# A change to a kernel

A Trainium2 kernel in Tile for eight cores. Each change is traced through the code before it is run; then its result is given, and at the end why.

## The inputs

From the reference program:

~~~python
kernel_name = 'mk_xattn_seq_d2_seqx_r8_557a71'
~~~

The reference program's inputs, by name, type and shape, before any split over the cores:

~~~text
x: bfloat16 [2, 512, 160]
ctx_2048: bfloat16 [2, 154, 256]
fside_S_0: bfloat16 [512]
L0_xattn_W_q: bfloat16 [160, 160]
L0_xattn_W_k: bfloat16 [256, 160]
L0_xattn_W_v: bfloat16 [256, 160]
L0_xattn_W_k_ip: bfloat16 [256, 160]
L0_xattn_W_v_ip: bfloat16 [256, 160]
L0_xattn_W_out: bfloat16 [160, 160]
L0_xattn_b_out: bfloat16 [160]
L1_xattn_a1_wq: bfloat16 [160, 1280]
L1_xattn_a1_wk: bfloat16 [160, 1280]
L1_xattn_a1_wv: bfloat16 [160, 1280]
L1_xattn_a1_wo: bfloat16 [1280, 160]
L1_xattn_a1_bo: bfloat16 [160]
L1_xattn_a2_wq: bfloat16 [160, 1280]
L1_xattn_a2_wk: bfloat16 [256, 1280]
L1_xattn_a2_wv: bfloat16 [256, 1280]
L1_xattn_a2_wo: bfloat16 [1280, 160]
L1_xattn_a2_bo: bfloat16 [160]
L1_xattn_ff_w1: bfloat16 [160, 1280]
L1_xattn_ff_b1: bfloat16 [1280]
L1_xattn_ff_w2: bfloat16 [640, 160]
L1_xattn_ff_b2: bfloat16 [160]
L1_xattn_ln1_g: bfloat16 [160]
L1_xattn_ln1_b: bfloat16 [160]
L1_xattn_ln2_g: bfloat16 [160]
L1_xattn_ln2_b: bfloat16 [160]
L1_xattn_ln3_g: bfloat16 [160]
L1_xattn_ln3_b: bfloat16 [160]
~~~

## The kernel

This version passes the check below. Parts that the changes do not touch are left out, as marked.

~~~python
import math
import concourse.bass as bass
from concourse import mybir
BF = mybir.dt.bfloat16
F32 = mybir.dt.float32
ACTF = mybir.ActivationFunctionType
ALU = mybir.AluOpType
AX = mybir.AxisListType
GROUPS = [list(range(8))]
# ... lines 10 to 15 stand in the diff
        "x": ("core_a", grp, None),
        "ctx_2048": ("core_a", None, None),
        "fside_S_0": (grp,),
        "L1_xattn_a1_wq": (None, grp),
# ... lines 20 to 23 left out
class Kernel:
    def __init__(self, tc, ins, outs, pool, psum):
        self.tc, self.nc, self.ins, self.out = tc, tc.nc, ins, outs[0]
        self.pool, self.psum = pool, psum
        self.run_pool = None
        self.t = {}
    def sb(self, name, shape, dtype=BF):
        t = (self.run_pool or self.pool).tile(list(shape), dtype, name=name)
        self.t[name] = t
        return t
    def big(self):
        return self.psum.tile([128, 1024], F32, name="big", tag="big", bufs=2)
    def sm(self, dtype=F32):
        n = 512 if dtype == F32 else 1024
        return self.psum.tile([128, n], dtype, name="sm", tag="sm", bufs=2)
    def pre(self):
        return self.psum.tile([128, 512], F32, name="pre", tag="pre", bufs=1)
    def after(self, inst, earlier):
        self.tc.add_manual_dep(inst.ins, earlier.ins.name,
                               mybir.DependencyInfo(mybir.DependencyClass.NoSync, mybir.DependencyReason.SCHED_ONLY),
                               reason="engine order")
    def warm(self, n, src):
        ps = self.pre()
        for _ in range(n):
            self.nc.tensor.matmul(ps[:], self.t["fill"][:, 0:128], src, start=True, stop=True)
    def acc(self):
        return self.psum.tile([128, 512], F32, name="acc", tag="acc", bufs=1)
    def acopy(self, out, in_):
        self.nc.scalar.copy(out, in_)
    def vcopy(self, out, in_):
        self.nc.vector.tensor_copy(out=out, in_=in_)
    def gcopy(self, out, in_):
        self.nc.gpsimd.tensor_copy(out=out, in_=in_)
    def rsqrt(self, out, in_, scale, half_ln, eps=None):
        kw = {} if eps is None else dict(bias=eps)
        self.nc.scalar.activation(out=out, in_=in_, func=ACTF.Ln, scale=scale, **kw)
        self.nc.scalar.activation(out=out, in_=out, func=ACTF.Exp, scale=-0.5, bias=half_ln)
    def load(self):
        nc, sb = self.nc, self.sb
        I = lambda n: self.ins[n]
        L0 = lambda n: self.ins["L0_xattn_" + n]
        L1 = lambda n: self.ins["L1_xattn_" + n]
        k80 = lambda ap: ap.rearrange("(p k) n -> p k n", p=80)
        e128 = lambda ap: ap.rearrange("(p k) n -> p k n", p=128)
        k128 = lambda ap: ap.rearrange("(k p) n -> p k n", p=128)
        def ld(eng, name, shape, src):
            t = sb(name, shape)
            eng.dma_start(out=t[:], in_=src)
        sp, act, g = nc.sync, nc.scalar, nc.gpsimd
        ld(sp, "ctx", [77, 2, 256], I("ctx_2048")[0].rearrange("(k p) e -> p k e", p=77))
        ld(act, "x", [128, 160], I("x")[0])
        ld(sp, "W_k", [128, 2, 160], e128(L0("W_k")[:, :]))
        ld(act, "W_q", [80, 2, 160], k80(L0("W_q")[:, :]))
        ld(sp, "W_v", [128, 2, 160], e128(L0("W_v")[:, :]))
        ld(act, "W_k_ip", [128, 2, 160], e128(L0("W_k_ip")[:, :]))
        nc.scalar.preload_act_table_set("natural_log_exp_and_others")
        ld(sp, "W_v_ip", [128, 2, 160], e128(L0("W_v_ip")[:, :]))
        ld(sp, "W_out", [80, 2, 160], k80(L0("W_out")[:, :]))
        for nm in ("wq", "wk"):
            t = sb("a1_" + nm, [80, 2, 384])
            sp.dma_start(out=t[:, :, 0:320], in_=k80(L1("a1_" + nm)[:, :]))
        ld(sp, "a1_wv", [80, 2, 320], k80(L1("a1_wv")[:, :]))
        ld(sp, "a2_wk", [128, 2, 1280], e128(L1("a2_wk")[:, :]))
        ld(sp, "a2_wv", [128, 2, 1280], e128(L1("a2_wv")[:, :]))
        t = sb("a1_wo", [128, 3, 160])
        sp.dma_start(out=t[:, 0:2, :], in_=k128(L1("a1_wo")[0:256, :]))
        sp.dma_start(out=t[0:64, 2, :], in_=L1("a1_wo")[256:320, :])
        ld(sp, "a2_wq", [80, 2, 1280], k80(L1("a2_wq")[:, :]))
        ld(sp, "a2_wo", [128, 10, 160], k128(L1("a2_wo")[:, :]))
        t = sb("ff_w1", [81, 2, 1280])
        sp.dma_start(out=t[0:80], in_=k80(L1("ff_w1")[:, :]))
        sp.dma_start(out=t[80:81, 1, :], in_=L1("ff_b1")[:].unsqueeze(0))
        ld(sp, "ff_w2", [128, 5, 160], L1("ff_w2")[:, :].rearrange("(p m) n -> p m n", p=128))
    def load_small(self, part):
        nc, sb, t, g = self.nc, self.sb, self.t, self.nc.gpsimd
        L1 = lambda n: self.ins["L1_xattn_" + n]
        row = lambda ap: ap[:].unsqueeze(0)
        if part == 0:
            mask = sb("mask", [128, 1])
            g.dma_start(out=mask[:], in_=self.ins["fside_S_0"][:].unsqueeze(1))
            brow = sb("brow", [1, 4, 160])
            g.dma_start(out=brow[:, 0, :], in_=row(self.ins["L0_xattn_b_out"]))
        lnp = sb(f"lnp{part}", [80, 2 + 2 * part, 2])
        names = ("ln1_g", "ln1_b") if part == 0 else ("ln2_g", "ln2_b", "ln3_g", "ln3_b")
        for k, nm in enumerate(names):
            g.dma_start(out=lnp[:, k, :], in_=L1(nm)[:].rearrange("(p k) -> p k", p=80))
        if part == 1:
            for k, nm in enumerate(("a1_bo", "a2_bo", "ff_b2")):
                g.dma_start(out=t["brow"][:, k + 1, :], in_=row(L1(nm)))
    def band(self, name, shape, width, base, pattern):
# ... lines 114 to 117 left out
        g.affine_select(out=t[:], in_=t[:], compare_op=ALU.is_ge, fill=0.0, base=base, pattern=pattern,
                        channel_multiplier=1)
        g.affine_select(out=t[:], in_=t[:], compare_op=ALU.is_ge, fill=0.0, base=width - 1 - base, pattern=neg,
                        channel_multiplier=-1)
        return t
    def consts(self):
        nc, sb, g, v = self.nc, self.sb, self.nc.gpsimd, self.nc.vector
        fill = sb("fill", [128, 512])
        v.memset(fill[:], 0.0)
        self.warm(WARM0, fill[:])
        ident = sb("ident", [128, 128])
        g.memset(ident[:], 0.0)
        g.affine_select(out=ident[:], in_=ident[:], compare_op=ALU.not_equal, fill=1.0, base=0,
                        pattern=[[-1, 128]], channel_multiplier=1)
        hm = self.band("hm", [128, 16], 8, 0, [[-8, 16]])
        jm = sb("jm", [128, 4], F32)
        v.tensor_reduce(out=jm[:], in_=hm[:].rearrange("p (g j) -> p j g", j=4), axis=AX.X, op=ALU.add)
        qm4 = sb("qm4", [128, 1], F32)
        v.tensor_reduce(out=qm4[:], in_=hm[:, 0::5], axis=AX.X, op=ALU.add)
        self.band("b32", [128, 4], 32, 0, [[-32, 4]])
        self.band("b22", [128, 4], 22, 0, [[-32, 4]])
        self.band("m80", [80, 20], 4, 0, [[-4, 20]])
        self.band("b26", [128, 4], 26, 0, [[-32, 4]])
        b26f = sb("b26f", [128, 4], F32)
        v.tensor_copy(out=b26f[:], in_=self.t["b26"][:])
        t = sb("VXA", [128, 20, 13])
        v.memset(t[:, :, 8:9], 1.0)
        zrow = sb("zrow", [1, 320])
        v.memset(zrow[:], 0.0)
        ones = sb("ones", [128, 128])
        v.memset(ones[:], 1.0)
        self.eps = sb("eps", [128, 1], F32)
        v.memset(self.eps[:], 1e-5)
        self.half_ln = sb("half_ln", [128, 1], F32)
        v.memset(self.half_ln[:], 10 * math.log(2.0))
        self.shift = sb("shift", [128, 1], F32)
        v.memset(self.shift[:], -SHIFT)
    def consts_late(self):
        sb, g = self.sb, self.nc.gpsimd
        self.b4 = self.nc.partition_id() & 4
        self.maskf = sb("maskf", [128, 1], F32)
        self.gcopy(self.maskf[:], self.t["mask"][:])
        self.lnpf = sb("lnpf", [80, 6, 2], F32)
        self.gcopy(self.lnpf[:, 0:2, :], self.t["lnp0"][:])
        t = sb("V2A", [128, 20, 65])
# ... lines 163 to 168 stand in the diff
        g.memset(t[:], 0.0)
        t = sb("nT3", [81, 2, 128])
        g.memset(t[:], 1.0)
        for nm in ("a1_wq", "a1_wk"):
            self.gcopy(self.t[nm][:, :, 320:384], self.t[nm][:, :, 256:320])
        self.load_small(1)
        self.gcopy(self.lnpf[:, 2:6, :], self.t["lnp1"][:])
    def consts_safe(self):
        sb, g = self.sb, self.nc.gpsimd
        sel = sb("sel", [128, 20, 128])
        g.memset(sel[:], 0.0)
        g.affine_select(out=sel[:], in_=sel[:], compare_op=ALU.not_equal, fill=1.0, base=0,
# ... lines 181 to 183 left out
        g.affine_select(out=selB[:, 0:4], in_=selB[:, 0:4], compare_op=ALU.not_equal, fill=1.0, base=0,
                        pattern=[[-1, 4], [-4, 4], [0, 32]], channel_multiplier=1)
        g.affine_select(out=selB[:, 4], in_=selB[:, 4], compare_op=ALU.not_equal, fill=1.0, base=-16,
# ... lines 187 to 189 left out
        g.affine_select(out=selB2[:], in_=selB2[:], compare_op=ALU.not_equal, fill=1.0, base=0,
# ... lines 191 to 193 left out
    def prep0(self):
        nc, sb, t = self.nc, self.sb, self.t
        mm = nc.tensor.matmul
        ident = t["ident"]
        ps = self.sm()
        for e in range(2):
            o = ps[:, 164 * e:164 * e + 164]
            c0 = t["ctx"][:, 0, e::2]
            c1 = t["ctx"][:, 1, e::2]
            mm(o[:, 4:81], c0, ident[0:77, 0:77], start=True, stop=True)
            mm(o[:, 81:154], c1, ident[0:77, 0:73], start=True, stop=True)
            mm(o[:, 0:4], c1, ident[0:77, 73:77], start=True, stop=True)
            mm(o[:, 154:164], c1, ident[0:77, 63:73], start=True, stop=True)
        cT = sb("ctxT", [128, 2, 164])
        self.vcopy(cT[:].rearrange("p e c -> p (e c)"), ps[:, 0:328])
        KT = sb("KT", [128, 2, 164])
        psK = self.big()
        for o, w, a, b in ((0, "W_k", 4, 164), (160, "W_k_ip", 0, 4)):
            for kc in range(2):
                mm(psK[:, o:o + b - a], t[w][:, kc, 0:128], cT[:, kc, a:b], start=kc == 0, stop=kc == 1)
        for o, w, a, b in ((164, "W_k", 4, 164), (324, "W_k_ip", 0, 4)):
            for kc in range(2):
                for j in range(4):
                    mm(psK[32 * j:32 * j + 32, o:o + b - a], t[w][:, kc, 128:160], cT[:, kc, a:b],
                       start=kc == 0, stop=kc == 1)
        self.acopy(KT[:].rearrange("p a b -> p (a b)"), psK[:, 0:328])
        psQ = self.big()
        pt = self.sm(BF)
        for k in range(2):
            nc.tensor.transpose(pt[0:80, 128 * k:128 * k + 128], t["x"][:, k::2], ident[:])
        xT = sb("xT", [80, 2, 128])
        self.vcopy(xT[:].rearrange("p a b -> p (a b)"), pt[0:80, 0:256])
        for kc in range(2):
            mm(psQ[:, 0:128], t["W_q"][:, kc, 0:128], xT[:, kc, :], start=kc == 0, stop=kc == 1)
        for kc in range(2):
            for j in range(4):
                mm(psQ[32 * j:32 * j + 32, 128:256], t["W_q"][:, kc, 128:160], xT[:, kc, :],
                   start=kc == 0, stop=kc == 1)
# ... lines 232 to 237 stand in the diff
        nc.scalar.mul(QM[:, 3, :], psQ[:, 0:128], t["jm"][:, 3:4])
        nc.scalar.mul(QM4[:], psQ[:, 128:256], t["qm4"][:])
        nc.vector.tensor_tensor(out=QX[:], in0=bq(32, 128, 4), in1=bj(32, 4), op=ALU.mult)
        for nm, c in (("KI", 0), ("KI4", 1)):
            o = sb(nm, [128, 4, 4])
            nc.gpsimd.tensor_tensor(out=o[:], in0=KT[:, c, 160:164].unsqueeze(1).broadcast_to([128, 4, 4]),
                                    in1=t["b32"][:].unsqueeze(2).broadcast_to([128, 4, 4]), op=ALU.mult)
    def persistent(self, f):
# ... lines 246 to 346 stand in the diff
        mT = self.run_pool.tile([128, 128], BF, name="mT", tag="mT", bufs=1)
        self.vcopy(mT[:], ps[:, 0:128])
        return mT
    def layer_norm_T(self, ps, k, out):
        nc, sb = self.nc, self.sb
# ... lines 352 to 358 left out
        nc.vector.tensor_scalar(out=xh[:], in0=ps, scalar1=mv[:, 0:1], scalar2=rs[:], op0=ALU.subtract, op1=ALU.mult)
        pt = [self.sm(BF), self.sm(BF)]
        for kc in range(2):
            self.gate = nc.tensor.transpose(pt[kc][0:80, 0:128], xh[:, kc::2], self.t["ident"][:])
        g = lambda kc: self.lnpf[:, 2 * k, kc:kc + 1]
        b = lambda kc: self.lnpf[:, 2 * k + 1, kc:kc + 1]
        nc.vector.tensor_scalar(out=out[0:80, 0, :], in0=pt[0][0:80, 0:128], scalar1=g(0), scalar2=b(0),
                                op0=ALU.mult, op1=ALU.add)
        nc.scalar.activation(out=out[0:80, 1, :], in_=pt[1][0:80, 0:128], func=ACTF.Identity, bias=b(1), scale=g(1))
    def split_residual(self, ps, k):
        hi = self.sb(f"hi{k}", [128, 160])
        lo = self.sb(f"lo{k}", [128, 160])
        self.acopy(hi[:], ps)
        self.nc.vector.tensor_tensor(out=lo[:], in0=ps, in1=hi[:], op=ALU.subtract)
        return hi, lo
    def open_residual(self, res, bias):
        mm = self.nc.tensor.matmul
        o = self.acc()[:, 0:160]
        for n, r in enumerate(res):
            mm(o, self.t["ident"][:], r[:], start=n == 0, stop=False)
        mm(o, self.t["ones"][0:1, :], self.t["brow"][:, bias, :], start=False, stop=False)
        return o
    def head_sums(self, o, n, A, B, B4, ra, rb, rb4):
        mm = self.nc.tensor.matmul
# ... lines 383 to 390 left out
    def layer0(self, safe):
        nc, sb, t = self.nc, self.sb, self.t
        mm = nc.tensor.matmul
        scale = 8 ** -0.5
        flat = lambda a: a.rearrange("p a b -> p (a b)")
        def kt(h, a, b):
            if h < 16:
                return t["KT"][32 * (h // 4):32 * (h // 4) + 32, 0, a:b]
            return t["KT"][32 * (h - 16):32 * (h - 16) + 32, 1, a:b]
        def qm(h):
            r = slice(32 * (h // 4), 32 * (h // 4) + 32)
            return t["QM"][r, h % 4, :] if h < 16 else t["QM4"][32 * (h - 16):32 * (h - 16) + 32, :]
        if safe:
            for j in range(5):
                hs = range(j, 16, 4) if j < 4 else range(16, 20)
                qb = (self.big(), self.big())
                for g, h in enumerate(hs):
# ... lines 408 to 416 left out
        ekw = dict(func=ACTF.Exp, scale=scale)
        def scores_a(o, g):
            r = slice(32 * g, 32 * g + 32) if g < 4 else slice(0, 32)
            mm(o, t["KT"][r, g // 4, 0:128], flat(t["QM"][r] if g < 4 else t["QX"][:]), start=True, stop=not safe)
            if safe:
                for j in range(4):
                    mm(o[:, 128 * j:128 * j + 128], t["sel"][:, 4 * g + j, :], mT[:], start=False, stop=j == 3)
        def scores_b(o, hs, sel):
            for g, h in enumerate(hs):
                mm(o[32 * g:32 * g + 32, :], kt(h, 128, 160), qm(h), start=True, stop=not safe)
            if safe:
                mm(o, t["selB"][:, sel].rearrange("p a b -> p (a b)"), mT[:], start=False, stop=True)
        SA = [self.big(), self.big()]
# ... lines 430 to 435 stand in the diff
        nc.scalar.activation(out=flat(EB[:]), in_=SB[:, 0:512], **ekw)
        nc.scalar.activation(out=flat(EA[:, 8:16, :]), in_=SA[1][:], **ekw)
        S4 = self.sm()
        scores_a(S4[:], 4)
# ... lines 440 to 449 stand in the diff
        WB = sb("WB", [128, 4, 128])
        WB4 = sb("WB4", [128, 128])
        q22 = lambda g: slice(32 * g, 32 * g + 22)
        for gp in range(2):
            ps = self.big()
            ea = flat(EA[:, 8 * gp:8 * gp + 8, :])
            for k in range(2):
                g = 2 * gp + k
                o = ps[:, 512 * k:512 * k + 512]
                mm(o, GA[:, 0:128], ea[:, 512 * k:512 * k + 512], start=True, stop=False)
                mm(o, GB[q22(g), 0:128], flat(EB[q22(g), :, :]), start=False, stop=True)
            nc.vector.tensor_tensor(out=flat(WA[:, 8 * gp:8 * gp + 8, :]), in0=ps[:], in1=ea, op=ALU.mult)
        psR = self.sm()
        self.head_sums(psR, 13, EA, EB, EB4, t["VXA"], t["VXB"], t["VX4"])
        R = sb("R", [128, 20, 13], F32)
# ... lines 465 to 470 stand in the diff
        mm(S4B[:, 192:208], t["QM4"][:], flat(t["KI4"][:]), start=True, stop=True)
        ipsc = sb("ipsc", [128, 80], F32)
        nc.scalar.mul(ipsc[:], S4B[:, 128:208], 2 * scale)
        ps = self.sm()
        ea = flat(EA[:, 16:20, :])
        mm(ps[:], GA[:, 0:128], ea, start=True, stop=False)
        for j in range(4):
            mm(ps[:, 128 * j:128 * j + 128], t["GX"][:, j, :], EB4[:], start=False, stop=j == 3)
        nc.vector.tensor_tensor(out=flat(WA[:, 16:20, :]), in0=ps[:], in1=ea, op=ALU.mult)
        ps = self.sm()
        for g in range(4):
            mm(ps[32 * g:32 * g + 32, :], GA[:, 128:160], flat(EA[:, 4 * g:4 * g + 4, :]), start=True, stop=False)
        for g in range(4):
            mm(ps[32 * g:32 * g + 32, :], GB[q22(g), 128:160], flat(EB[q22(g), :, :]), start=False, stop=True)
        nc.vector.tensor_tensor(out=flat(WB[:]), in0=ps[:], in1=flat(EB[:]), op=ALU.mult)
        ps = self.sm()
        for j in range(4):
            mm(ps[32 * j:32 * j + 32, 0:128], GA[:, 128:160], EA[:, 16 + j, :], start=True, stop=False)
# ... lines 489 to 513 stand in the diff
        self.rsqrt(rn[:], ss[:], 1.0, 0.0)
        b4 = lambda a: a[:].unsqueeze(2).broadcast_to([128, 20, 4])
        v4 = lambda a: a[:].rearrange("p (h n) -> p h n", n=4)
        sem = sb("sem", [128, 80], F32)
        nc.vector.tensor_tensor(out=v4(sem), in0=R[:, :, 9:13], in1=b4(rn), op=ALU.mult)
        fu = sb("fu", [128, 80], F32)
        nc.vector.tensor_tensor(out=fu[:], in0=ipsc[:], in1=sem[:], op=ALU.add)
        if safe:
            m4 = sb("m4", [128, 20], F32)
            nc.vector.tensor_reduce(out=m4[:], in_=v4(fu), axis=AX.X, op=ALU.max)
            nc.vector.tensor_tensor(out=v4(fu), in0=v4(fu), in1=b4(m4), op=ALU.subtract)
# ... lines 525 to 529 left out
        nc.vector.reciprocal(out=r4[:], in_=s4)
        pp = sb("pp", [128, 80])
        nc.vector.scalar_tensor_tensor(out=v4(pp), in0=v4(e4), scalar=self.maskf[:], in1=b4(r4),
                                       op0=ALU.mult, op1=ALU.mult)
        pt = self.sm(BF)
        nc.tensor.transpose(pt[0:80, 0:128], pp[:], t["ident"][:])
        pT = sb("pT", [80, 128])
        self.vcopy(pT[:], pt[0:80, 0:128])
        mm(x1, pT[:], t["VW"][:], start=False, stop=True)
        return x1
    def attn1(self, safe, x1):
        nc, sb, t, tc = self.nc, self.sb, self.t, self.tc
# ... lines 542 to 555 stand in the diff
        V1 = t["V1"]
        def project(p):
            for dst, w, cp in ((KT, "a1_wk", self.vcopy), (QT, "a1_wq", self.acopy if p == 0 else self.vcopy)):
                ps = self.sm()
                for kc in range(2):
# ... lines 561 to 573 stand in the diff
            for p in range(3):
                for rt in range(4):
                    for j in range(2 if p < 2 else 1):
                        ps = self.sm()
                        r = slice(64 * j, 64 * j + 64)
                        mm(ps[:], QT[r, p, 128 * rt:128 * rt + 128], KT[r, p, :], start=True, stop=True)
                        nc.vector.tensor_reduce(out=t["mrow"][:, 4 * (2 * p + j) + rt:4 * (2 * p + j) + rt + 1],
                                                in_=ps[:], axis=AX.X, op=ALU.max, negate=True)
            mT = self.max_to_rows()
        def sub_max(o, h, r0=0, n=4):
            if safe:
                for rt in range(n):
                    mm(o[:, 128 * rt:128 * rt + 128], t["sel"][:, 4 * h + r0 + rt, :], mT[:], start=False, stop=rt == n - 1)
        E1 = sb("E1", [128, 2, 4, 2, 512])
        E4 = sb("E4", [128, 2, 2, 2, 256])
# ... lines 589 to 603 stand in the diff
                r = slice(64 * (c % 2), 64 * (c % 2) + 64)
                o = ps[:, 512 * (c % 2) + 256 * (c // 2):512 * (c % 2) + 256 * (c // 2) + 256]
                mm(o, KT[r, 2, 128 * c:128 * c + 128], QT[r, 2, 256 * rh:256 * rh + 256], start=True, stop=not safe)
                sub_max(o, 4, 2 * rh, 2)
            nc.scalar.activation(out=E4[:, rh].rearrange("p a b r -> p (a b r)"), in_=ps[:], **ekw)
        def pv(h, e, r0, n):
            ps = self.sm()
            for rt in range(n):
                for c in range(4):
                    mm(ps[:, 65 * rt:65 * rt + 65], e(c, r0 + rt), V1[:, c, h, :], start=c == 0, stop=c == 3)
            o = ps[:, 0:65 * n].rearrange("p (r d) -> p r d", d=65)
            rc = self.recs[:, 20 + 4 * h + r0:20 + 4 * h + r0 + n]
            nc.vector.reciprocal(out=rc, in_=o[:, :, 64])
            nc.vector.tensor_tensor(out=O1[:, r0:r0 + n, h, :], in0=o[:, :, 0:64],
                                    in1=rc.unsqueeze(2).broadcast_to([128, n, 64]), op=ALU.mult)
        def flip(p, r0, n, cp):
            w = 128 if p < 2 else 64
            pt = self.sm(BF)
            for rt in range(n):
                nc.tensor.transpose(pt[0:w, 128 * rt:128 * rt + 128],
                                    O1[:, r0 + rt, 2 * p:2 * p + w // 64, :].rearrange("p h d -> p (h d)"), t["ident"][:])
            cp(O1T[0:w, p, 128 * r0:128 * r0 + 128 * n], pt[0:w, 0:128 * n])
        def out_proj(ps, q, p):
            w = 128 if p < 2 else 64
            for k in range(2):
# ... lines 629 to 653 stand in the diff
        for q in range(2):
            mm(W[q][:, 0:320], t["zrow"][:, 0:128], t["zrow"][:], start=True, stop=False)
            for p in range(2):
                out_proj(W[q], q, p)
        for q in range(2):
            pv(4, lambda c, rt: E4[:, q, c % 2, c // 2, 128 * (rt - 2 * q):128 * (rt - 2 * q) + 128], 2 * q, 2)
            flip(2, 2 * q, 2, self.vcopy if q else self.acopy)
# ... lines 661 to 673 stand in the diff
        return x2
    def attn2(self, safe, x2):
        nc, sb, t = self.nc, self.sb, self.t
        mm = nc.tensor.matmul
        nT = sb("nT2", [80, 2, 128])
        self.layer_norm_T(x2, 1, nT)
        res = self.split_residual(x2, 1)
        QT = sb("QT2", [128, 10, 128])
        KT, V2A, V2B = t["KT2"], t["V2A"], t["V2B"]
        for q in range(3):
            pr = range(4 * q, min(10, 4 * q + 4))
            ps = self.sm()
            for n, p in enumerate(pr):
# ... lines 687 to 689 left out
            (self.acopy if q % 2 else self.vcopy)(
                QT[:, 4 * q:4 * q + len(pr), :].rearrange("p a b -> p (a b)"), ps[:, 0:128 * len(pr)])
        if safe:
            for p in range(10):
                ps = self.big()
                for j in range(2):
                    r = slice(64 * j, 64 * j + 64)
                    mm(ps[:, 512 * j:512 * j + 154], QT[r, p, :], KT[r, p, 0:154], start=True, stop=True)
# ... lines 698 to 703 left out
        ekw = dict(func=ACTF.Exp, scale=0.125, **({} if safe else dict(bias=self.shift[:])))
        for k, (p0, n) in enumerate(((0, 4), (4, 4), (8, 2))):
            ps = self.big()
            for p in range(p0, p0 + n):
                for j in range(2):
                    r = slice(64 * j, 64 * j + 64)
                    o = ps[:, 512 * j + 128 * (p - p0):512 * j + 128 * (p - p0) + 128]
                    mm(o, KT[r, p, 0:128], QT[r, p, :], start=True, stop=not safe)
                    if safe:
                        mm(o, t["sel"][:, 2 * p + j, :], mT[:], start=False, stop=True)
            nc.scalar.activation(out=EA[:, :, p0:p0 + n, :].rearrange("p j i r -> p j (i r)"),
                                 in_=ps[:].rearrange("p (a b) -> p a b", a=2)[:, :, 0:128 * n], **ekw)
            b0, nb = p0 // 2, n // 2
            ps = self.sm()
            for i in range(b0, b0 + nb):
                o = ps[:, 128 * (i - b0):128 * (i - b0) + 128]
                for k in range(4):
                    r = slice(64 * (k % 2), 64 * (k % 2) + 64)
                    mm(o[32 * k:32 * k + 32, :], KT[r, 2 * i + k // 2, 128:160], QT[r, 2 * i + k // 2, :],
                       start=True, stop=not safe)
                if safe:
                    mm(o, t["selB2"][:, i].rearrange("p a b -> p (a b)"), mT[:], start=False, stop=True)
            nc.scalar.activation(out=EB[:, b0:b0 + nb, :].rearrange("p i r -> p (i r)"), in_=ps[:, 0:128 * nb], **ekw)
        O2 = sb("O2", [128, 20, 64])
        O2T = sb("O2T", [128, 10, 128])
        x3 = self.open_residual(res, 2)
        for i in range(5):
            ps = self.sm()
            mm(ps[:, 0:260], EB[:, i, :], V2B[:, i].rearrange("p a b -> p (a b)"), start=True, stop=False)
            for k in range(4):
                h = 4 * i + k
                mm(ps[:, 65 * k:65 * k + 65], EA[:, h % 2, h // 2, :], V2A[:, h, :], start=False, stop=k == 3)
            pv = ps[:, 0:260].rearrange("p (r d) -> p r d", d=65)
            rc = self.recs[:, 40 + 4 * i:44 + 4 * i]
            nc.vector.reciprocal(out=rc, in_=pv[:, :, 64])
            nc.vector.tensor_tensor(out=O2[:, 4 * i:4 * i + 4, :], in0=pv[:, :, 0:64],
                                    in1=rc.unsqueeze(2).broadcast_to([128, 4, 64]), op=ALU.mult)
            pt = self.sm(BF)
# ... lines 742 to 749 left out
    def ffn(self, x3):
        nc, sb, t, tc = self.nc, self.sb, self.t, self.tc
        mm = nc.tensor.matmul
        nT = t["nT3"]
        self.layer_norm_T(x3, 2, nT)
        res = self.split_residual(x3, 2)
        h = []
        for part in (1, 0):
            ps = self.big()
# ... lines 759 to 766 left out
        for c in (slice(0, 384), slice(384, 640)):
            nc.scalar.activation(out=gl[:, c], in_=h[0][:, c], func=ACTF.Gelu)
            nc.vector.tensor_tensor(out=act[:, c], in0=h[1][:, c], in1=gl[:, c], op=ALU.mult)
        x4 = self.open_residual(res, 3)
# ... lines 771 to 773 left out
        self.vcopy(ob[:], x4)
        allo = sb("allo", [128, 1280])
        with tc.collective(replica_groups=GROUPS, shared_outs=[allo[:]], sems=1) as cc:
            (recv,) = cc.sems
            inc = cc.remote_dma_broadcast_einops(allo[:], ob[:], remote_sem=recv,
                                                 repeat="R (a b) f -> S (R a) (b f)", sizes=dict(b=8))
            cc.wait_inc(recv, inc, acquire=[allo[:]])
        nc.sync.dma_start(out=self.out[:, :, :].flatten().rearrange("(p f) -> p f", p=128), in_=allo[:])
    def check(self):
        nc, sb, t, tc = self.nc, self.sb, self.t, self.tc
# ... lines 784 to 788 left out
        ps = self.sm()
        nc.tensor.matmul(ps[:, 0:80], t["ones"][:], good[:], start=True, stop=True)
# ... lines 791 to 793 left out
        nc.vector.tensor_scalar(out=bad[:], in0=low[:].broadcast_to([128, 2]), scalar1=127.5, scalar2=None,
                                op0=ALU.is_lt)
        bads = sb("bads", [128, 8, 2])
        with tc.collective(replica_groups=GROUPS, shared_outs=[bads[:]], sems=1) as cc:
            (recv,) = cc.sems
            inc = cc.remote_dma_broadcast_einops(bads[:], bad[:], remote_sem=recv, repeat="R p f -> S p R f")
# ... lines 800 to 802 left out
    def run(self, safe):
        x1 = self.layer0(safe)
        x2 = self.attn1(safe, x1)
        x3 = self.attn2(safe, x2)
        if not safe:
            self.check()
        self.ffn(x3)
def kernel(tc, ins, outs):
    nc = tc.nc
# ... lines 812 to 823 stand in the diff
                k.consts_safe()
                k.run(True)
~~~

## The check

Each version is built for the chip and then run in the instruction-level simulator with its race detector on. The run must end, and the outputs must be finite and agree with the reference within bounds. A version can fail by a data race, a semaphore race, a deadlock, NaN or inf, wrong values, a read of memory that it has not written, or a refusal by the build. The simulator fills memory that was never written with NaN and refuses most reads of bytes that still belong to an earlier tile. Tile gives a tile its slot at its first write; tiles of one tag take their slots in the order in which the code first writes them, while other ready work may be reordered; a deadlock over slots is found when the kernel is built.

## Change 1, to the kernel above

~~~diff
--- before.py
+++ after.py
@@ -10,6 +10,7 @@
 SHIFT = 30.0
 DEN_LIMIT = 1e28
 WARM0 = 6
+IDLE_A2A = 6
 def input_shard_spec():
     grp = ("core_b", "hbm")
     return {
@@ -163,6 +164,7 @@
         g.memset(t[:, :, 64:65], 1.0)
         t = sb("V2B", [128, 5, 4, 65])
         self.gcopy(t[:, :, :, 64:65], self.t["b26"][:].unsqueeze(1).unsqueeze(3).broadcast_to([128, 5, 4, 1]))
+        sb("KT2", [128, 10, 160])
         t = sb("V1", [128, 4, 5, 65])
         g.memset(t[:, :, :, 64:65], 1.0)
         t = sb("a2a_in", [128, 8, 160])
@@ -232,6 +234,7 @@
         QM = sb("QM", [128, 4, 128])
         QM4 = sb("QM4", [128, 128])
         QX = sb("QX", [32, 4, 128])
+        self.gram()
         bq = lambda P, c, n: psQ[0:P, c:c + 128].unsqueeze(1).broadcast_to([P, n, 128])
         bj = lambda P, n: t["jm"][0:P, 0:n].unsqueeze(2).broadcast_to([P, n, 128])
         nc.vector.tensor_tensor(out=QM[:, 0:3, :], in0=bq(128, 0, 3), in1=bj(128, 3), op=ALU.mult)
@@ -246,101 +249,123 @@
         run_pool, self.run_pool = self.run_pool, None
         f()
         self.run_pool = run_pool
-    def prep0b(self):
+    def gram(self):
+        nc, sb, t = self.nc, self.sb, self.t
+        mm = nc.tensor.matmul
+        cT = t["ctxT"]
+        self.psG = ps = self.pre()
+        for kc in range(2):
+            mm(ps[:, 0:164], cT[:, kc, 4:132], cT[:, kc, :], start=kc == 0, stop=kc == 1)
+        for kc in range(2):
+            for j in range(4):
+                mm(ps[32 * j:32 * j + 32, 164:328], cT[:, kc, 132:164], cT[:, kc, :], start=kc == 0, stop=kc == 1)
+        sq = sb("sq", [128, 2, 4])
+        nc.vector.tensor_tensor(out=sq[:], in0=cT[:, :, 0:4], in1=cT[:, :, 0:4], op=ALU.mult)
+        for kc in range(2):
+            mm(ps[:, 328:332], t["ones"][:], sq[:, kc, :], start=kc == 0, stop=kc == 1)
+    def gram_evac(self):
+        nc, sb, t, ps = self.nc, self.sb, self.t, self.psG
+        G = sb("G", [128, 2, 164])
+        self.vcopy(G[:].rearrange("p a b -> p (a b)"), ps[:, 0:328])
+        t["GA"], t["GB"] = G[:, 0, 4:164], G[:, 1, 4:164]
+        inv = sb("inv", [128, 4], F32)
+        nc.vector.tensor_scalar(out=inv[:], in0=ps[:, 328:332], scalar1=1e-24, scalar2=None, op0=ALU.max)
+        GX = sb("GX", [128, 4, 128])
+        nc.gpsimd.tensor_tensor(out=GX[:], in0=G[:, 1, 4:132].unsqueeze(1).broadcast_to([128, 4, 128]),
+                                in1=t["b22"][:].unsqueeze(2).broadcast_to([128, 4, 128]), op=ALU.mult)
+    def values0(self):
         nc, sb, t = self.nc, self.sb, self.t
         mm = nc.tensor.matmul
         cT = t["ctxT"]
         ps = self.pre()
         for kc in range(2):
-            mm(ps[:, 0:164], cT[:, kc, 4:132], cT[:, kc, :], start=kc == 0, stop=kc == 1)
+            mm(ps[:, 0:160], cT[:, kc, 4:132], t["W_v"][:, kc, :], start=kc == 0, stop=kc == 1)
         for kc in range(2):
             for j in range(4):
-                mm(ps[32 * j:32 * j + 32, 164:328], cT[:, kc, 132:164], cT[:, kc, :], start=kc == 0, stop=kc == 1)
-        sq = sb("sq", [128, 2, 4])
-        nc.vector.tensor_tensor(out=sq[:], in0=cT[:, :, 0:4], in1=cT[:, :, 0:4], op=ALU.mult)
-        for kc in range(2):
-            mm(ps[:, 328:332], t["ones"][:], sq[:, kc, :], start=kc == 0, stop=kc == 1)
-        GA = sb("GA", [128, 160])
-        self.acopy(GA[:], ps[:, 4:164])
-        GB = sb("GB", [128, 160])
-        self.acopy(GB[:], ps[:, 168:328])
-        GX = sb("GX", [128, 4, 128])
-        nc.gpsimd.tensor_tensor(out=GX[:], in0=GB[:, 0:128].unsqueeze(1).broadcast_to([128, 4, 128]),
-                                in1=t["b22"][:].unsqueeze(2).broadcast_to([128, 4, 128]), op=ALU.mult)
-        inv = sb("inv", [128, 4], F32)
-        nc.vector.tensor_scalar(out=inv[:], in0=ps[:, 328:332], scalar1=1e-24, scalar2=None, op0=ALU.max)
+                mm(ps[32 * j:32 * j + 32, 160:320], cT[:, kc, 132:164], t["W_v"][:, kc, :], start=kc == 0, stop=kc == 1)
+        for k in range(2):
+            for kc in range(2):
+                mm(ps[0:80, 320 + 4 * k:324 + 4 * k], t["W_v_ip"][:, kc, k::2], cT[:, kc, 0:4],
+                   start=kc == 0, stop=kc == 1)
+        return ps
+    def values0_evac(self, ps):
+        nc, sb, t, g = self.nc, self.sb, self.t, self.nc.gpsimd
+        inv, G = t["inv"], t["G"]
         self.rsqrt(inv[:], inv[:], 2.0 ** 20, self.half_ln[:])
         VXA = t["VXA"]
+        vb = sb("vb", [128, 168])
+        self.acopy(VXA[:, :, 0:8], ps[:, 0:160].rearrange("p (h d) -> p h d", d=8))
+        self.acopy(vb[:], ps[:, 160:328])
         VXB = sb("VXB", [128, 4, 4, 13])
         VX4 = sb("VX4", [128, 4, 13])
+        tipB = sb("tipB", [128, 4])
+        nc.vector.tensor_tensor(out=tipB[:], in0=G[:, 1, 0:4], in1=inv[:], op=ALU.mult)
+        nc.vector.tensor_tensor(out=VXA[:, :, 9:13], in0=G[:, 0, 0:4].unsqueeze(1).broadcast_to([128, 20, 4]),
+                                in1=inv[:].unsqueeze(1).broadcast_to([128, 20, 4]), op=ALU.mult)
         b22 = t["b22"]
-        nc.vector.tensor_tensor(out=VXA[:, :, 9:13], in0=ps[:, 0:4].unsqueeze(1).broadcast_to([128, 20, 4]),
-                                in1=inv[:].unsqueeze(1).broadcast_to([128, 20, 4]), op=ALU.mult)
-        tipB = sb("tipB", [128, 4])
-        nc.vector.tensor_tensor(out=tipB[:], in0=ps[:, 164:168], in1=inv[:], op=ALU.mult)
         bm = lambda n: b22[:].unsqueeze(2).unsqueeze(3).broadcast_to([128, 4, 4, n])
         b4 = lambda n: b22[:].unsqueeze(2).broadcast_to([128, 4, n])
+        v = vb[:, 0:160].rearrange("p (g j d) -> p g j d", j=4, d=8)
         self.gcopy(VXB[:, :, :, 8:9], bm(1))
         self.gcopy(VX4[:, :, 8:9], b4(1))
-        tb = tipB[:].unsqueeze(1).broadcast_to([128, 4, 4])
-        nc.gpsimd.tensor_tensor(out=VX4[:, :, 9:13], in0=tb, in1=b4(4), op=ALU.mult)
+        g.tensor_tensor(out=VX4[:, :, 0:8], in0=v[:, 4], in1=b4(8), op=ALU.mult)
+        g.tensor_tensor(out=VXB[:, :, :, 0:8], in0=v[:, 0:4], in1=bm(8), op=ALU.mult)
+        g.tensor_tensor(out=VX4[:, :, 9:13], in0=tipB[:].unsqueeze(1).broadcast_to([128, 4, 4]), in1=b4(4), op=ALU.mult)
         for j in range(4):
             self.gcopy(VXB[:, :, j, 9:13], VX4[:, :, 9:13])
+        vd = sb("vd", [80, 2, 20, 4])
+        for k in range(2):
+            g.tensor_tensor(out=vd[:, k], in0=vb[0:80, 160 + 4 * k:164 + 4 * k].unsqueeze(1).broadcast_to([80, 20, 4]),
+                            in1=t["m80"][:].unsqueeze(2).broadcast_to([80, 20, 4]), op=ALU.mult)
+    def ip_out(self):
+        nc, sb, t = self.nc, self.sb, self.t
         ps = self.pre()
-        for kc in range(2):
-            mm(ps[:, 0:160], cT[:, kc, 4:132], t["W_v"][:, kc, :], start=kc == 0, stop=kc == 1)
-        for kc in range(2):
-            for j in range(4):
-                mm(ps[32 * j:32 * j + 32, 160:320], cT[:, kc, 132:164], t["W_v"][:, kc, :], start=kc == 0, stop=kc == 1)
-        self.acopy(VXA[:, :, 0:8], ps[:, 0:160].rearrange("p (h d) -> p h d", d=8))
-        v = ps[:, 160:320].rearrange("p (g j d) -> p g j d", j=4, d=8)
-        nc.vector.tensor_tensor(out=VXB[:, :, :, 0:8], in0=v[:, 0:4], in1=bm(8), op=ALU.mult)
-        nc.vector.tensor_tensor(out=VX4[:, :, 0:8], in0=v[:, 4], in1=b4(8), op=ALU.mult)
-    def prep0c(self):
-        nc, sb, t = self.nc, self.sb, self.t
+        for k in range(2):
+            nc.tensor.matmul(ps[0:80, 0:160], t["vd"][:, k].rearrange("p h n -> p (h n)"), t["W_out"][:, k, :],
+                             start=k == 0, stop=k == 1)
+        VW = sb("VW", [80, 160])
+        self.acopy(VW[:], ps[0:80, 0:160])
+    def prep2(self):
+        nc, t = self.nc, self.t
         mm = nc.tensor.matmul
         cT = t["ctxT"]
-        ps = self.pre()
-        for k in range(2):
-            for kc in range(2):
-                mm(ps[0:80, 4 * k:4 * k + 4], t["W_v_ip"][:, kc, k::2], cT[:, kc, 0:4], start=kc == 0, stop=kc == 1)
-        vd = sb("vd", [80, 2, 20, 4])
-        for k in range(2):
-            nc.vector.tensor_tensor(out=vd[:, k], in0=ps[0:80, 4 * k:4 * k + 4].unsqueeze(1).broadcast_to([80, 20, 4]),
-                                    in1=t["m80"][:].unsqueeze(2).broadcast_to([80, 20, 4]), op=ALU.mult)
-        for k in range(2):
-            mm(ps[0:80, 8:168], vd[:, k].rearrange("p h n -> p (h n)"), t["W_out"][:, k, :], start=k == 0, stop=k == 1)
-        VW = sb("VW", [80, 160])
-        self.acopy(VW[:], ps[0:80, 8:168])
-    def prep2(self, gate):
-        nc, sb, t = self.nc, self.sb, self.t
-        mm = nc.tensor.matmul
-        cT = t["ctxT"]
-        KT2 = sb("KT2", [128, 10, 160])
+        KT2 = t["KT2"]
         for q in range(4):
             ps = self.pre()
-            ps_p = range(3 * q, min(10, 3 * q + 3))
-            for n, p in enumerate(ps_p):
+            pr = range(3 * q, min(10, 3 * q + 3))
+            for n, p in enumerate(pr):
                 for kc in range(2):
-                    m = mm(ps[:, 160 * n:160 * n + 160], t["a2_wk"][:, kc, 128 * p:128 * p + 128], cT[:, kc, 0:160],
-                           start=kc == 0, stop=kc == 1)
-                    if p == 0:
-                        self.after(m, gate)
-            self.vcopy(KT2[:, 3 * q:3 * q + len(ps_p), :].rearrange("p a b -> p (a b)"), ps[:, 0:160 * len(ps_p)])
+                    mm(ps[:, 160 * n:160 * n + 160], t["a2_wk"][:, kc, 128 * p:128 * p + 128], cT[:, kc, 0:160],
+                       start=kc == 0, stop=kc == 1)
+            yield
+            self.bg_copy(KT2[:, 3 * q:3 * q + len(pr), :].rearrange("p a b -> p (a b)"), ps[:, 0:160 * len(pr)])
+            yield
         for c0, n in ((0, 512), (512, 512), (1024, 256)):
             ps = self.pre()
             for kc in range(2):
                 mm(ps[:, 0:n], cT[:, kc, 0:128], t["a2_wv"][:, kc, c0:c0 + n], start=kc == 0, stop=kc == 1)
-            self.vcopy(t["V2A"][:, c0 // 64:(c0 + n) // 64, 0:64], ps[:, 0:n].rearrange("p (h d) -> p h d", d=64))
+            yield
+            self.bg_copy(t["V2A"][:, c0 // 64:(c0 + n) // 64, 0:64], ps[:, 0:n].rearrange("p (h d) -> p h d", d=64))
+            yield
             ps = self.pre()
             for kc in range(2):
                 for j in range(4):
                     mm(ps[32 * j:32 * j + 32, 0:n], cT[:, kc, 128:160], t["a2_wv"][:, kc, c0:c0 + n],
                        start=kc == 0, stop=kc == 1)
+            yield
             i0, ni = c0 // 256, n // 256
             nc.vector.tensor_tensor(out=t["V2B"][:, i0:i0 + ni, :, 0:64],
                                     in0=ps[:, 0:n].rearrange("p (i k d) -> p i k d", k=4, d=64),
                                     in1=t["b26"][:].unsqueeze(1).unsqueeze(3).broadcast_to([128, ni, 4, 64]), op=ALU.mult)
+            yield
+    def bg(self, n, copy=None):
+        if self.fast:
+            self.bg_copy = copy or self.vcopy
+            for _ in range(n):
+                next(self.background, None)
+    def idle(self, n, src=None):
+        if self.fast:
+            self.warm(n, self.t["fill"][:] if src is None else src)
     def max_to_rows(self):
         ps = self.sm(BF)
         self.nc.tensor.transpose(ps[:, 0:128], self.t["mrow"][:], self.t["ident"][:])
@@ -430,6 +455,8 @@
         for g in range(4):
             scores_a(SA[g // 2][:, 512 * (g % 2):512 * (g % 2) + 512], g)
         nc.scalar.activation(out=flat(EA[:, 0:8, :]), in_=SA[0][:], **ekw)
+        if not safe:
+            self.persistent(self.gram_evac)
         SB = self.sm()
         for j in range(4):
             scores_b(SB[:, 128 * j:128 * j + 128], range(j, 16, 4), j)
@@ -440,10 +467,11 @@
         nc.scalar.activation(out=flat(EA[:, 16:20, :]), in_=S4[:], **ekw)
         S4B = self.acc()
         scores_b(S4B[:, 0:128], range(16, 20), 4)
+        if not safe:
+            psV = self.values0()
         nc.scalar.activation(out=EB4[:], in_=S4B[:, 0:128], **ekw)
         if not safe:
-            self.persistent(self.prep0b)
-            self.persistent(self.prep0c)
+            self.persistent(lambda: self.values0_evac(psV))
             self.persistent(self.consts_late)
         GA, GB = t["GA"], t["GB"]
         WA = sb("WA", [128, 20, 128])
@@ -465,6 +493,11 @@
         self.acopy(R[:].rearrange("p h d -> p (h d)"), psR[:, 0:260])
         den2 = self.recs[:, 0:20]
         nc.gpsimd.tensor_tensor(out=den2, in0=R[:, :, 8], in1=R[:, :, 8], op=ALU.mult)
+        rec = sb("rec", [128, 20], F32)
+        nc.vector.reciprocal(out=rec[:], in_=R[:, :, 8])
+        text = sb("text", [128, 160])
+        nc.gpsimd.tensor_tensor(out=text[:].rearrange("p (h d) -> p h d", d=8), in0=R[:, :, 0:8],
+                                in1=rec[:].unsqueeze(2).broadcast_to([128, 20, 8]), op=ALU.mult)
         for j in range(4):
             mm(S4B[:, 128:192].rearrange("p (g j n) -> p g j n", j=4, n=4)[:, :, j, :], t["QM"][:, j, :], t["KI"][:],
                start=True, stop=True)
@@ -489,25 +522,23 @@
         for j in range(4):
             mm(ps[32 * j:32 * j + 32, 0:128], GB[q22(j), 128:160], EB4[q22(j), :], start=False, stop=True)
         nc.vector.tensor_tensor(out=WB4[:], in0=ps[:, 0:128], in1=EB4[:], op=ALU.mult)
+        x1 = self.acc()[:, 0:160]
+        mm(x1, t["ident"][:], t["x"][:], start=True, stop=False)
+        mm(x1, t["ones"][0:1, :], t["brow"][:, 0, :], start=False, stop=False)
+        if not safe:
+            self.persistent(self.ip_out)
+        pt = self.sm(BF)
+        for kc in range(2):
+            nc.tensor.transpose(pt[0:80, 128 * kc:128 * kc + 128], text[:, kc::2], t["ident"][:])
+        tT = sb("tT", [80, 2, 128])
+        self.acopy(tT[:].rearrange("p a b -> p (a b)"), pt[0:80, 0:256])
+        for kc in range(2):
+            mm(x1, tT[:, kc, :], t["W_out"][:, kc, :], start=False, stop=False)
+        self.bg(2, self.acopy)
         ones = t["ones"][:, 0:20].unsqueeze(2)
         b22 = t["b22"][:].unsqueeze(2)
         psN = self.sm()
         self.head_sums(psN, 1, WA, WB, WB4, ones, b22.unsqueeze(2).broadcast_to([128, 4, 4, 1]), b22)
-        rec = sb("rec", [128, 20], F32)
-        nc.vector.reciprocal(out=rec[:], in_=R[:, :, 8])
-        text = sb("text", [128, 160])
-        nc.gpsimd.tensor_tensor(out=text[:].rearrange("p (h d) -> p h d", d=8), in0=R[:, :, 0:8],
-                                in1=rec[:].unsqueeze(2).broadcast_to([128, 20, 8]), op=ALU.mult)
-        x1 = self.acc()[:, 0:160]
-        mm(x1, t["ident"][:], t["x"][:], start=True, stop=False)
-        mm(x1, t["ones"][0:1, :], t["brow"][:, 0, :], start=False, stop=False)
-        pt = self.sm(BF)
-        for kc in range(2):
-            nc.tensor.transpose(pt[0:80, 128 * kc:128 * kc + 128], text[:, kc::2], t["ident"][:])
-        tT = sb("tT", [80, 2, 128])
-        self.acopy(tT[:].rearrange("p a b -> p (a b)"), pt[0:80, 0:256])
-        for kc in range(2):
-            mm(x1, tT[:, kc, :], t["W_out"][:, kc, :], start=False, stop=False)
         ss = sb("ss", [128, 20], F32)
         nc.vector.scalar_tensor_tensor(out=ss[:], in0=den2, scalar=1e-24, in1=psN[:, 0:20], op0=ALU.mult, op1=ALU.max)
         rn = sb("rn", [128, 20], F32)
@@ -542,14 +573,14 @@
         mm = nc.tensor.matmul
         nT = sb("nT1", [80, 2, 128])
         self.layer_norm_T(x1, 0, nT)
-        gate = self.gate
         every = sb("every", [80, 8, 256])
         with tc.collective(replica_groups=GROUPS, shared_outs=[every[:]], sems=1) as cc:
             (recv,) = cc.sems
             inc = cc.remote_dma_broadcast_einops(every[:], nT[:].rearrange("p a b -> p (a b)"), remote_sem=recv,
                                                  repeat="R p f -> S p R f")
+            res = self.split_residual(x1, 0)
+            self.bg(6)
             cc.wait_inc(recv, inc, acquire=[every[:]])
-        res = self.split_residual(x1, 0)
         ev = every[:, bass.ds(self.b4, 4), :]
         KT = sb("KT1", [128, 3, 512])
         QT = sb("QT1", [128, 3, 512])
@@ -561,13 +592,12 @@
                     mm(ps[:].rearrange("p (s r) -> p s r", s=4), t[w][:, kc, 128 * p:128 * p + 128],
                        ev[:, :, 128 * kc:128 * kc + 128], start=kc == 0, stop=kc == 1)
                 cp(dst[:, p, :], ps[:])
-        def values():
-            for c in range(4):
-                ps = self.sm()
-                e1 = every[:, bass.ds(self.b4 + c, 1), :].rearrange("p a f -> p (a f)")
-                for kc in range(2):
-                    mm(ps[:, 0:320], e1[:, 128 * kc:128 * kc + 128], t["a1_wv"][:, kc, :], start=kc == 0, stop=kc == 1)
-                self.vcopy(V1[:, c, :, 0:64], ps[:, 0:320].rearrange("p (h d) -> p h d", d=64))
+        def values(c):
+            ps = self.sm()
+            e1 = every[:, bass.ds(self.b4 + c, 1), :].rearrange("p a f -> p (a f)")
+            for kc in range(2):
+                mm(ps[:, 0:320], e1[:, 128 * kc:128 * kc + 128], t["a1_wv"][:, kc, :], start=kc == 0, stop=kc == 1)
+            self.vcopy(V1[:, c, :, 0:64], ps[:, 0:320].rearrange("p (h d) -> p h d", d=64))
         if safe:
             for p in range(3):
                 project(p)
@@ -589,15 +619,14 @@
         O1 = sb("O1", [128, 4, 5, 64])
         O1T = sb("O1T", [128, 3, 512])
         ekw = dict(func=ACTF.Exp, scale=0.125, **({} if safe else dict(bias=self.shift[:])))
-        def scores(p):
-            for c in range(4):
-                ps = self.big()
-                for j in range(2):
-                    r = slice(64 * j, 64 * j + 64)
-                    mm(ps[:, 512 * j:512 * j + 512], KT[r, p, 128 * c:128 * c + 128], QT[r, p, :],
-                       start=True, stop=not safe)
-                    sub_max(ps[:, 512 * j:512 * j + 512], 2 * p + j)
-                nc.scalar.activation(out=E1[:, p, c].rearrange("p j r -> p (j r)"), in_=ps[:], **ekw)
+        def scores(p, c):
+            ps = self.big()
+            for j in range(2):
+                r = slice(64 * j, 64 * j + 64)
+                mm(ps[:, 512 * j:512 * j + 512], KT[r, p, 128 * c:128 * c + 128], QT[r, p, :],
+                   start=True, stop=not safe)
+                sub_max(ps[:, 512 * j:512 * j + 512], 2 * p + j)
+            nc.scalar.activation(out=E1[:, p, c].rearrange("p j r -> p (j r)"), in_=ps[:], **ekw)
         def scores_last(rh):
             ps = self.big()
             for c in range(4):
@@ -629,25 +658,36 @@
                 rt = 2 * q + k
                 mm(ps[:, 160 * k:160 * k + 160], O1T[0:w, p, 128 * rt:128 * rt + 128], t["a1_wo"][0:w, p, :],
                    start=False, stop=k == 1 and p == 2)
+        pv0 = lambda p, j: pv(2 * p + j, lambda c, rt: E1[:, p, c, j, 128 * rt:128 * rt + 128], 0, 4)
         if not safe:
             project(0)
-        scores(0)
+        scores(0, 0)
+        scores(0, 1)
         if not safe:
             project(1)
-        values()
+        scores(0, 2)
+        values(0)
+        values(1)
+        scores(0, 3)
+        values(2)
+        values(3)
+        scores(1, 0)
+        pv0(0, 0)
+        scores(1, 1)
+        pv0(0, 1)
+        scores(1, 2)
         if not safe:
             project(2)
-        scores(1)
-        for j in range(2):
-            pv(j, lambda c, rt: E1[:, 0, c, j, 128 * rt:128 * rt + 128], 0, 4)
         flip(0, 0, 4, self.vcopy)
+        scores(1, 3)
+        self.bg(4)
         scores_last(0)
+        self.bg(2)
+        pv0(1, 0)
         scores_last(1)
-        for j in range(2):
-            pv(2 + j, lambda c, rt: E1[:, 1, c, j, 128 * rt:128 * rt + 128], 0, 4)
+        pv0(1, 1)
+        self.bg(2)
         flip(1, 0, 4, self.vcopy)
-        if not safe:
-            self.persistent(lambda: self.prep2(gate))
         a2a_in = t["a2a_in"]
         Wt = self.big()
         W = [Wt[:, 512 * q:512 * q + 512] for q in range(2)]
@@ -661,13 +701,15 @@
             out_proj(W[q], q, 2)
             (self.vcopy if q == 0 else self.acopy)(a2a_in[:, bass.ds(self.b4 + 2 * q, 2), :],
                                                    W[q][:, 0:320].rearrange("p (k f) -> p k f", k=2))
+        self.bg(100)
         a2a_out = sb("a2a_out", [128, 8, 160])
         with tc.collective(replica_groups=GROUPS, shared_outs=[a2a_out[:]], sems=1) as cc:
             (recv,) = cc.sems
             inc = cc.remote_dma_broadcast_einops(a2a_out[:], a2a_in[:], remote_sem=recv,
                                                  rearrange="R p S f -> S p R f")
+            x2 = self.open_residual(res, 1)
+            self.idle(IDLE_A2A)
             cc.wait_inc(recv, inc, acquire=[a2a_out[:]])
-        x2 = self.open_residual(res, 1)
         for s in range(4):
             mm(x2, t["ident"][:], a2a_out[:, bass.ds(self.b4 + s, 1), :].rearrange("p a f -> p (a f)"),
                start=False, stop=s == 3)
@@ -812,12 +854,16 @@
     with tc.sbuf_pool(name="sbuf", bufs=1) as pool, tc.psum_pool(name="ps", bufs=1) as psum:
         k = Kernel(tc, ins, outs, pool, psum)
         k.recs = pool.tile([128, 80], F32, name="recs")
-        k.consts()
-        k.load()
-        k.prep0()
-        k.load_small(0)
-        with tc.sbuf_pool(name="fast", bufs=1) as k.run_pool:
+        k.fast = True
+        with tc.sbuf_pool(name="fast", bufs=1) as run_pool, tc.manual_schedule():
+            k.load()
+            k.consts()
+            k.load_small(0)
+            k.prep0()
+            k.background = k.prep2()
+            k.run_pool = run_pool
             k.run(False)
+            k.fast = False
             flag = nc.values_load(k.flag[0:1, 0:1], min_val=0, max_val=1)
         with tc.If(flag > 0):
             with tc.sbuf_pool(name="safe", bufs=1) as k.run_pool:
~~~

### Trace

1. Hunks in diff order.
 - `IDLE_A2A = 6`: a constant.
 - `consts_late`: names `KT2` [128,10,160] with no write.
 - `prep0`: calls `gram()` between the psQ matmuls and the QM products. It uses tag "pre" (1 buffer), `sq` and `ones`.
 - `prep0b/prep0c` become `gram`, `gram_evac` (G, GA, GB, inv, GX), `values0`, `values0_evac` (vb, VXA, VXB, VX4, tipB, vd) and `ip_out` (VW).
 - `prep2` becomes a generator with `bg` and `idle`.
 - `layer0`: new call sites; `rec`/`text` and the x1 opening move earlier.
 - `attn1`: residual split and `bg(6)` sit inside the first collective; `values(c)` and `scores(p,c)` are split and interleaved; x2 opens inside the second collective, with `idle`.
 - `kernel`: `tc.manual_schedule()`, load before consts, fast pool opened first.

2. Does the one "pre" slot ever need a release that is written later? The order is: warm in `consts` (no reader), then `gram` (psG). `gram_evac` reads `ps[:, 0:328]` and `ps[:, 328:332]`, and only afterwards does `values0` call `self.pre()`. psV is read by two `acopy` calls in `values0_evac`; `ip_out` takes the slot later and empties it with `self.acopy(VW[:], ps[0:80, 0:160])`; `bg(2)` comes after. No reader of an old tile stands behind the first write of the next.

3. Generator count: q=0..3 give 2 yields each, 8 in all; three value chunks give 4 yields each, 12 in all; 20 together. Calls: 2 (q=0 matmul and copy), 6 (q=1..3), 4 (chunk 0 whole), 2 (chunk 512 part A), 2 (part B), 100 (the last chunk). Every pause leaves an even number taken, so "pre" is always evacuated when other code resumes. `idle` follows `bg(100)`. The last chunk has c0=1024, n=256: heads 16..20, and V2B index 4, in range. `for _ in range(n): next(self.background, None)` tolerates exhaustion.

4. Who writes KT2 before `attn2`? `self.bg_copy(KT2[:, 3 * q:3 * q + len(pr), :]...)` covers 0:3, 3:6, 6:9 and 9:10. `sb` under `persistent` puts it in the main pool, so the safe run finds it as well. The generator body first runs at `self.bg(2, ...)`, after `self.persistent(self.consts_late)`, so `t["KT2"]` exists. Closed.

5. G against the old GA/GB: psG columns 0:164 become G[:,0], and 164:328 become G[:,1]. `G[:, 0, 4:164]` is old `ps[:, 4:164]`; `G[:, 1, 4:164]` is old `ps[:, 168:328]`. tipB's `G[:, 1, 0:4]` is `ps[:, 164:168]`. Are all bytes of `ps[:, 0:328]` written? The first group has 128 output partitions over 0:164; the second covers 32*j for j=0..3 over 164:328. All are written, and 328:332 come from `ones` [128,128], also over 128 partitions.

6. Accumulation bits in `gram` and `values0`: the Trainium skill's PSUM page says a first matmul clears bits over the bank on the quadrants it writes. In `gram`, columns 0:164 finish before the j loop; kc=0 opens quadrants 0..3 and kc=1 adds, one group per quadrant. In `values0` the three areas also run one after another. No open group is cleared.

7. Is every byte of psV that is read also written? Writes in `values0`:
 - `mm(ps[:, 0:160], ...)`: 128 partitions.
 - `mm(ps[32 * j:32 * j + 32, 160:320], ...)`: j=0..3, 128 partitions.
 - `mm(ps[0:80, 320 + 4 * k:324 + 4 * k], t["W_v_ip"][:, kc, k::2], ...)`: k=0 gives 320:324, k=1 gives 324:328, on partitions 0..79 only, since `k::2` of 160 columns is 80 stationary columns.
 Reads in `values0_evac`: `self.acopy(VXA[:, :, 0:8], ps[:, 0:160]...)` is covered. `self.acopy(vb[:], ps[:, 160:328])` with `vb` [128,168] reads all 128 partitions of 160..327. Partitions 80..127 of columns 320..327 have no write in this tile.

8. Could another write supply those bytes? "pre" has one buffer, so the same bank held psG, whose columns 164:328 were written on all partitions, and before that warm's zeros. The bytes physically hold Gram values of the earlier tile psG. The matmul with M=80 may set written bits on 96 partitions, but by the PSUM page inactive partitions keep old data, and quadrant 96..127 is not even touched. No memset of psV exists. So the ScalarE copy reads 48 partitions times 8 fp32 columns that still belong to the earlier tile, which the check refuses. The later use `vb[0:80, 160 + 4 * k:...]` never consumes them, so values would be unharmed, but the read itself happens. The removed code read only `ps[0:80, 4 * k:4 * k + 4]`.

9. Does anything guard that copy? `psV = self.values0()` and `self.persistent(lambda: self.values0_evac(psV))` stand under `if not safe`, and the kernel calls `k.run(False)` always. It runs on every core and every schedule.

10. Remaining GpSimd operands: `v` is now a view of `vb`, in SBUF, and vd reads `vb`, also SBUF, so the rule that GpSimd cannot touch PSUM holds. tipB is written by Vector before VX4 reads it.

11. acc slot: S4B is last read by `nc.scalar.mul(ipsc[:], S4B[:, 128:208], ...)`, ahead of `x1 = self.acc()`. x1's readers are layer norm and `split_residual`, the latter now inside the first collective; x2 opens in the second. Its operands `hi`, `lo`, `ones` and `brow` are earlier writes. No slot cycle.

12. attn1 order: `project(0)` precedes `scores(0,0)`; `project(1)` precedes `scores(1,0)`; all `values(c)` precede `pv0(0,0)`; `project(2)` precedes `scores_last(0)`; `flip(0,...)` follows both `pv0(0,*)`; `flip(1,...)` follows `pv0(1,1)`. Each `big` and `sm` tile is emptied inside its own helper, so two slots each suffice. In the safe run, `fast = False` turns `bg` and `idle` off.

13. Startup: `consts` writes `fill` before `warm` and `ident`/`ones` before `prep0`; `run_pool` is still None then, so these go to the main pool. The builder's treatment of collectives under `manual_schedule` cannot be settled from the printed lines.

14. Weighing: slots, order and operands close. The fault is `self.acopy(vb[:], ps[:, 160:328])`, certain on every schedule and early in `layer0`. Forecast: the run stops at that copy, reading PSUM bytes of partitions 80..127 that this tile never wrote.

Verdict before the run: it reads memory that it has not written, or goes out of bounds (chance of passing: 9 in 100).

### Result

The version read memory that it had not written, or went out of bounds.

~~~text
concourse.bass_interp.WorkerFailure: Worker process crashed during simulation: 1 (exit code 1), 2 (exit code 1), 3 (exit code 1), 4 (exit code 1), 5 (exit code 1), 6 (exit code 1), 7 (exit code 1), 8 (exit code 1)
Worker 1 raised RuntimeError: Attempt to read data for psum tensor pre_323 (id: 12) accessed memory that's potentially conflicting with
- pre_257 (line 41, id: 6)
(The other worke
~~~

## Trying a fix

Step 7 found this fault. The tile `pre_323` fits psV and `pre_257` fits psG, the earlier tile in the one "pre" slot; the message is cut and names neither the instruction nor the partitions. The repair tried here confines the read of columns 320:328 to partitions 0..79.

~~~diff
--- before.py
+++ after.py
@@ -296,5 +296,6 @@
         vb = sb("vb", [128, 168])
         self.acopy(VXA[:, :, 0:8], ps[:, 0:160].rearrange("p (h d) -> p h d", d=8))
-        self.acopy(vb[:], ps[:, 160:328])
+        self.acopy(vb[:, 0:160], ps[:, 160:320])
+        self.acopy(vb[0:80, 160:168], ps[0:80, 320:328])
         VXB = sb("VXB", [128, 4, 4, 13])
         VX4 = sb("VX4", [128, 4, 13])
~~~

Both copies now read only bytes that `values0` writes. The unwritten corner of `vb` has no reader: `v` takes columns 0:160 and `vd` takes `vb[0:80, ...]`. The patch adds one ScalarE instruction and no space. The stopped run never reached `ip_out`, the background generator or the collectives under `manual_schedule`, so a second fault may have been hidden there; the traced slots and counts close, which favours a pass. Chance of passing: 81 in 100.

The patched version passed the check.

The run confirms that the patched version passes, including `ip_out`, the background generator and the collectives that the stopped run had not reached; it was not run on a chip. The patch cures the fault: the copy of columns 320:328 now reads only the partitions that `values0` writes. It gives up one merged copy, which becomes two, and keeps the rest of the change. The printed code shows no second place to mend.

## Why change 1 failed

The rule that decides the case comes with the check: most reads of bytes that still belong to an earlier tile are refused, this ScalarE copy's among them, whether or not the value is used later. Before the change `prep0c` read this product only as `ps[0:80, 4 * k:4 * k + 4]`, the partitions that its matmuls wrote.

On a chip the copy would bring leftover values into `vb[80:128, 160:168]`. The code reads those columns only as `vb[0:80, 160 + 4 * k:164 + 4 * k]`, so the outputs would not change; only the checker objects. Not run on a chip.

The trace in hindsight. The forecast was right. Steps 7 and 8 decided it. Recounted, both hold, as do the 20 yields and the 2+6+4+2+2 calls of step 3.

Two details are wrong, without effect on the verdict. Step 3's "heads 16..20" is the slice 16:20, so heads 16 to 19. Step 12's "Each `big` and `sm` tile is emptied inside its own helper" does not fit `Wt = self.big()`, which is read in the body of `attn1`; no other `big` tile is taken in between, so its conclusion on slots stands.

Step 13's doubt about collectives under `manual_schedule` rested on what is not printed; the patched version passes with that code unchanged, which settles it for this check only.

To carry over. When several PSUM copies are merged into one wider copy, compare the partition range of every matmul that wrote those columns with the partitions the merged copy reads, even where the extra partitions are never used later.
